# A change to a kernel

A Trainium2 kernel in raw Bass. Each change is traced through the code before it is run; then its result is given, and at the end why.

## The inputs

From the reference program:

~~~python
kernel_name = 'mk_seq_preln_d1_jaxref_r8_cb554c'
_drawn_inputs = setup_inputs
def setup_inputs(seed: int=0):
    np.random.seed(seed)
    _w = jnp.asarray
    def _L0_attn_setup():
        import jax, jax.numpy as jnp
        import numpy as np
        D_MODEL = 256
        N_HEADS = 16
        N_KV = 4
        GROUP = N_HEADS // N_KV
        D_K = D_MODEL // N_HEADS
        D_V = D_MODEL // N_KV
        THETA = 10000.0
        Q_DIM = N_HEADS * D_K
        K_DIM = N_KV * D_K
        V_DIM = N_KV * D_V
        def _apply_rope(t, sin, cos):
            half = t.shape[-1] // 2
            x1, x2 = (t[..., :half], t[..., half:])
            rot = jnp.concatenate([-x2, x1], axis=-1)
            return t * cos + rot * sin
        key = jax.random.key(seed)
        k1, k2, k3 = jax.random.split(key, 3)
        x = jax.random.normal(k1, (2, 256, D_MODEL), dtype=jnp.float32)
        W_attn = jax.random.normal(k2, (D_MODEL, Q_DIM + K_DIM + V_DIM), dtype=jnp.float32) * 0.02
        W_out = jax.random.normal(k3, (N_HEADS * D_V, D_MODEL), dtype=jnp.float32) * 0.02
        b_out = jnp.zeros((D_MODEL,), dtype=jnp.float32)
        return {'x': x, 'W_attn': W_attn, 'W_out': W_out, 'b_out': b_out}
    _L0_attn_in = _L0_attn_setup()
    def _L0_ffn_setup():
        import jax, jax.numpy as jnp
        import numpy as np
        B, S, D, E, R, TOP_K = (4, 512, 256, 6, 16, 2)
        key = jax.random.key(seed)
        ks = jax.random.split(key, 9)
        scale = 0.02
        return {'x': jax.random.normal(ks[0], (B, S, D), dtype=jnp.float32), 'W_base': jax.random.normal(ks[1], (D, D), dtype=jnp.float32) * scale, 'b_base': jax.random.normal(ks[2], (D,), dtype=jnp.float32) * scale, 'A_s': jax.random.normal(ks[3], (D, R), dtype=jnp.float32) * scale, 'B_s': jax.random.normal(ks[4], (R, D), dtype=jnp.float32) * scale, 'A_r': jax.random.normal(ks[5], (E, D, R), dtype=jnp.float32) * scale, 'B_r': jax.random.normal(ks[6], (E, R, D), dtype=jnp.float32) * scale, 'W_router': jax.random.normal(ks[7], (D, E), dtype=jnp.float32) * scale, 'b_router': jax.random.normal(ks[8], (E,), dtype=jnp.float32) * scale}
    _L0_ffn_in = _L0_ffn_setup()
    _d = {'L0_attn_x': _L0_attn_in['x'], 'L0_attn_W_attn': _L0_attn_in['W_attn'], 'L0_attn_W_out': _L0_attn_in['W_out'], 'L0_attn_b_out': _L0_attn_in['b_out'], 'L0_ffn_W_base': _L0_ffn_in['W_base'], 'L0_ffn_b_base': _L0_ffn_in['b_base'], 'L0_ffn_A_s': _L0_ffn_in['A_s'], 'L0_ffn_B_s': _L0_ffn_in['B_s'], 'L0_ffn_A_r': _L0_ffn_in['A_r'], 'L0_ffn_B_r': _L0_ffn_in['B_r'], 'L0_ffn_W_router': _L0_ffn_in['W_router'], 'L0_ffn_b_router': _L0_ffn_in['b_router']}
    _x0 = _d['L0_attn_x']
    _d['L0_attn_x'] = jax.random.normal(jax.random.fold_in(jax.random.key(seed), 1), (4, 1024, 256), dtype=_x0.dtype)
    del _x0
    return _d
def setup_inputs(seed=0):
    import zlib
    import numpy as np
    out = dict(_drawn_inputs(seed))
    spreads = {'L0_attn_b_out': (0.0, 0.718)}
    factors = {'L0_attn_W_attn': 8.0,
     'L0_attn_W_out': 8.0,
     'L0_ffn_b_base': 23.416,
     'L0_ffn_A_r': 7.5,
     'L0_ffn_B_r': 7.496,
     'L0_ffn_W_router': 8.0,
     'L0_ffn_b_router': 36.079,
     'L0_ffn_A_s': 8.0,
     'L0_ffn_B_s': 8.0}
    for name, (base, spread) in spreads.items():
        noise = np.random.default_rng([zlib.crc32(name.encode()), seed]).standard_normal(out[name].shape)
        drawn = base * np.exp(spread * noise) if base else spread * noise
        out[name] = jnp.asarray(drawn.astype(out[name].dtype))
    for name, factor in factors.items():
        out[name] = (out[name] * factor).astype(out[name].dtype)
    return out
~~~

## The kernel

This version passes the check below. Parts that the changes do not touch are left out, as marked.

~~~python
from contextlib import ExitStack, contextmanager
import concourse.bass as bass
from concourse import mybir
F32 = mybir.dt.float32
BF16 = mybir.dt.bfloat16
ALU = mybir.AluOpType
ACT = mybir.ActivationFunctionType
AX = mybir.AxisListType
P = 128
B, L, D = 4, 1024, 256
HEADS, KV = 16, 4
HPG = HEADS // KV
DK, DV = D // HEADS, D // KV
QK = HEADS * DK + KV * DK
QKV = QK + KV * DV
DC = D // P
TILES = B * L // P
TPB = L // P
HALF = TPB // 2
HT = HALF * P
GROUPS = B * KV
EPS = 1e-5
SCALE = DK ** -0.5
RUNS = ((0, 3, 0, 0), (3, 2, 1, 0), (5, 1, 2, 0))
SLOTS = 6
PARTS = 3
PC = -(-PARTS * QK // P)
PC_ROWS = PARTS * QK - (PC - 1) * P
KS = SLOTS * DK
NSH = 3
E, R, TOP_K = 6, 16, 2
NLR = R + E * R
NF = D + NLR + E
STEPS = 2 * 2 * TPB
LEAD = 24
RING = 8
NFETCH = 2 * len(RUNS) + 1
NMISC = 10
FSET = 2
SETS = TILES // FSET
FREE = 2
@contextmanager
def rounds(nc, eng, end, step, start=0):
# ... lines 44 to 46 left out
def layer_kernel(nc, x, w_attn, w_out, b_out, w_base, b_base, a_s, b_s, a_r, b_r,
# ... lines 48 to 50 left out
    with ExitStack() as ctx:
        def sb(name, shape, dt=F32):
            return ctx.enter_context(nc.sbuf_tensor(name, shape, dt))
        def sem(name):
            return ctx.enter_context(nc.semaphore(name))
        qk_dram = nc.dram_tensor("qk_parts", [B, PARTS * QK, L], BF16).ap()
        v_dram = nc.dram_tensor("v_rows", [B, KV, P, TPB * DV], F32).ap()
        xs = sb("xs", [P, TILES, D])
        wa = sb("wa", [P, DC, QKV])
        wf = sb("wf", [P, DC, NF])
# ... lines 61 to 64 left out
        id32 = sb("id32", [P, P])
        id16 = sb("id16", [P, P], BF16)
        masks_sb = sb("masks_sb", [P, E * 2 * E])
        stats = sb("stats", [P, 4, 6])
        moments = sb("moments", [P, 4, 2])
        var_eps = sb("var_eps", [P, 4])
        rstd = sb("rstd", [P, 4])
        neg_half = sb("neg_half", [P, 2])
        xhat = sb("xhat", [P, 4, D])
        xhat_t = sb("xhat_t", [P, 4, DC, P])
# ... lines 75 to 107 left out
        apart = sem("apart")
        ps = ctx.enter_context(nc.psum_tensor("ps", [P, 8, 512], F32))
# ... lines 110 to 179 left out
        with nc.Block() as block:
            @block.sync
            def _(sp):
                def load_x(hb, par):
                    sp.dma_start(xs[:, bass.ts(hb, HALF), :],
                                 x_t[:, bass.ts(hb, HALF), :]).then_inc(x_in[par], 16)
                def half_row(b, par, last=False):
                    if not last:
                        sp.wait_ge(x_in[par], 16 * (b + 1))
                        sp.sem_inc(apart, 1)
                        load_x(2 * b + par + 2, par)
                    store(sp, b, par)
                load_x(0, 0)
                sp.wait_ge(x_in[0], 16)
                load_x(1, 1)
                with rounds(nc, sp, B - 1, 1) as b:
                    half_row(b, 0)
                    half_row(b, 1)
                for par in range(2):
                    sp.wait_ge(a_stored[par], 1 + 16 * nstores)
                for i in range(2):
                    fetch(sp, i, i)
                fetch_wo(sp, 0, 0)
                half_row(B - 1, 0, last=True)
# ... lines 204 to 222 left out
                def step(b, u):
                    t = TPB * b + u
                    if isinstance(b, int) and t == -2:
                        pool.wait_ge(first_in, 16 * nfirst)
                    if exists(t + 2):
                        rotate(t + 2, (u + 2) % TPB)
                    if exists(t + 6):
                        slot = slice((u + 6) % 4, (u + 6) % 4 + 1)
                        pool.wait_ge(a_var, t + 7)
                        nc.gpsimd.tensor_tensor(rstd[:, slot], var_eps[:, slot], neg_half[:, 0:1],
                                                ALU.pow).then_inc(a_rstd, 1)
# ... lines 234 to 287 left out
            def _(act):
                def load(dst, src, done):
                    act.dma_start(dst, src).then_inc(done, 16)
                load(wa[:, :, :], w_attn.rearrange("(c p) n -> p c n", p=P), first_in)
                load(id32[:, :], ident, first_in)
# ... lines 293 to 313 left out
                def step(b, u):
                    t = TPB * b + u
                    p = u % 2
                    if exists(t):
                        par, cols = u // HALF, slice(u % HALF * P, (u % HALF + 1) * P)
                        act.wait_ge(a_partt, FREE + t + 1)
                        if u % HALF == 0:
                            act.wait_ge(a_stored[par], 1 + 16 * nstores * b)
                        bank = ps[:, bank_pt + p, :].bitcast(BF16).rearrange("p (c n) -> p c n", n=P)
                        nc.scalar.copy(parts_t[:, par, 0:PC - 1, cols], bank[:, 0:PC - 1, :]).then_inc(a_kept, 1)
                        nc.scalar.copy(parts_t[0:PC_ROWS, par, PC - 1, cols],
                                       bank[0:PC_ROWS, PC - 1, :]).then_inc(a_kept, 1)
                    if exists(t + 4):
                        act.wait_ge(a_xt, FREE + t + 5)
                        act.wait_ge(a_proj, FREE + t + 3)
                        nc.scalar.copy(xhat_t[:, p].rearrange("p c n -> p (c n)"),
                                       ps[:, bank_xt + p, 0:D]).then_inc(a_xts, 1)
                    if exists(t + 3):
                        row, v = b + (u + 3) // TPB, (u + 3) % TPB
                        vpar, vu = v // HALF, v % HALF
                        act.wait_ge(a_proj, FREE + t + 4)
                        act.wait_ge(a_rope, 3 * FREE + 3 * (t + 2))
                        nc.scalar.copy(qk[:, 1 - p, :], ps[:, bank_qk + 1 - p, 0:QK]).then_inc(a_qk, 1)
                        if vu == 0:
                            act.wait_ge(a_stored[vpar], 1 + 16 * nstores * row)
                        nc.scalar.copy(v_out[:, vpar].rearrange("p g (n e) -> p g n e", e=DV)[:, :, vu, :],
                                       ps[:, bank_v + 1 - p, 0:D].rearrange("p (g e) -> p g e", e=DV)
                                       ).then_inc(a_v, 1)
# ... lines 342 to 344 left out
            def _(pe):
# ... lines 346 to 349 left out
                def step(b, u):
                    t = TPB * b + u
                    p = u % 2
                    if exists(t):
                        pe.wait_ge(a_split, t + 1)
                        pe.wait_ge(a_kept, 2 * FREE + 2 * (t - 1))
                        bank = ps[:, bank_pt + p, :].bitcast(BF16)
                        for c in range(PC):
                            n = min(P, PARTS * QK - c * P)
                            mm = nc.tensor.transpose(bank[0:n, c * P:(c + 1) * P],
                                                     parts[:, p, c * P:c * P + n], id16[:, :])
                        mm.then_inc(a_partt, 1)
                    if exists(t + 4):
                        pe.wait_ge(a_xhat, t + 5)
                        pe.wait_ge(a_xts, FREE + t + 3)
                        for c in range(DC):
                            mm = nc.tensor.transpose(ps[:, bank_xt + p, c * P:(c + 1) * P],
                                                     xhat[:, p, c * P:(c + 1) * P], id32[:, :])
                        mm.then_inc(a_xt, 1)
                    if exists(t + 3):
                        pe.wait_ge(a_xts, FREE + t + 4)
                        pe.wait_ge(a_qk, FREE + t + 2)
                        pe.wait_ge(a_v, FREE + t + 2)
                        for bank, lo, hi in ((bank_qk, 0, QK), (bank_v, QK, QKV)):
                            for c in range(DC):
                                mm = nc.tensor.matmul(ps[:, bank + 1 - p, 0:hi - lo], xhat_t[:, 1 - p, c, :],
                                                      wa[:, c, lo:hi], start=(c == 0), stop=(c == DC - 1))
                        mm.then_inc(a_proj, 1)
                pipelined(pe, step, 4)
        b_s1 = sem("b_s1")
# ... lines 380 to 392 left out
        b_ctx = sem("b_ctx")
        bank_s1, bank_s2, bank_ctx, bank_misc = 0, 4, 6, 7
        nchain = 4
        with nc.Block() as block:
            def body(eng, step):
                for s in range(STEPS):
                    step(0, 0, s)
# ... lines 400 to 409 left out
            def projected(step, i, e, s):
                blk = s // TPB - 1
                for (half, k), shared, alone in (((0, 0), 1, 1), ((0, 1), 2, 3), ((1, 0), 5, 5), ((1, 1), 7, 7)):
                    if s % TPB == (shared if blk in (0, 2) else alone):
                        if blk >= 0:
                            step(i, e, blk, half, k, used(i, (blk, half)))
                        elif not (isinstance(i, int) and i == 0):
                            step(i - 1, 1 - e, blk + 4, half, k, used(i, (blk, half)))
            def last(i):
                return isinstance(i, int) and i == GROUPS - 1
            def s1_bank(j, qt, slots):
                return bank_s1 + 2 * (j % slots if slots == 3 else qt % 2)
            def tile_at(i, e, n):
# ... lines 423 to 426 left out
            def _(sp):
                def put_shift(i, e, pair):
                    sp.wait_ge(b_rows, 2 * i + pair + 1)
                    sp.sem_inc(apart, 1)
                    for h in range(2):
                        sp.dma_start(q3[e][KS:KS + NSH, 2 * pair + h, :],
                                     shift_rows[pair][h * NSH:(h + 1) * NSH, :]).then_inc(b_shift, 16)
                def group(i, e, first=False):
                    if not first and not last(i):
                        sp.wait_ge(b_misc, NMISC * i + 1)
                        sp.sem_inc(apart, 1)
                    if not last(i):
                        fetch_wo(sp, i + 1, 1 - e)
                    put_shift(i, e, 1)
                    if not last(i):
                        put_shift(i + 1, 1 - e, 0)
                    if not isinstance(i, int) or i + 2 < GROUPS:
                        sp.wait_ge(b_pv, RING + STEPS * (i + 1))
                        sp.sem_inc(apart, 1)
                        fetch(sp, i + 2, e)
                store(sp, B - 1, 1)
                for par in range(2):
                    sp.wait_ge(a_stored[par], 1 + 16 * nstores * B)
                put_shift(0, 0, 0)
                group(0, 0, first=True)
                with rounds(nc, sp, GROUPS - 3, 2, start=1) as i1:
                    for e in (1, 0):
                        group(i1 + (1 - e), e)
                for i in range(GROUPS - 3, GROUPS):
                    group(i, i % 2)
            @block.tensor
            def _(pe):
                pe.sem_inc(b_pv, RING)
                def scores_max(j, e, h, qt, slots=2):
                    pair_bank = s1_bank(j, qt, slots)
                    if slots == 2 or j >= slots:
                        pe.wait_ge(b_exp1, FREE + j - slots + 1)
                    for k in range(2):
                        mm = nc.tensor.matmul(ps[:, pair_bank + k, :], q3[e][0:KS, h, qt * P:(qt + 1) * P],
                                              k3[e][0:KS, k * HT:(k + 1) * HT], start=True, stop=True)
                    mm.then_inc(b_s1, 1)
                def shift_rows_t(unit, use, pair):
                    pe.wait_ge(b_parts, unit + 1)
                    pe.wait_ge(b_read, use)
                    rows = ps[0:2 * NSH, bank_misc, :].bitcast(BF16)
                    for qt in range(TPB):
                        mm = nc.tensor.transpose(rows[:, qt * P:(qt + 1) * P],
                                                 shift_parts[:, qt].rearrange("p h k -> p (h k)"), id16[:, :])
                    mm.then_inc(b_misc, 1)
                def scores(i, e, s):
                    pair, qh, kt = s // 16, s // TPB % 2, s % TPB
# ... lines 478 to 480 left out
                    for h in range(2):
                        mm = nc.tensor.matmul(ps[:, bank_s2 + h, :], k3[e][0:KS + NSH, kt * P:(kt + 1) * P],
                                              q3[e][0:KS + NSH, 2 * pair + h, qh * HT:(qh + 1) * HT],
                                              start=True, stop=True)
                    mm.then_inc(b_s2, 1)
                def context(i, e, s):
                    kt = s % TPB
# ... lines 488 to 490 left out
                    for h in range(2):
                        mm = nc.tensor.matmul(ps[h * DV:(h + 1) * DV, bank_ctx, :], vg[e][:, kt, :],
                                              probs[:, s % RING, h, :], start=(kt == 0), stop=(kt == TPB - 1))
                    mm.then_inc(b_pv, 1)
                def project(i, e, blk, half, k, use):
                    if k == 0:
# ... lines 497 to 505 left out
                    if k == 1:
                        mm.then_inc(b_misc, 1)
                def step(i, e, s):
                    ahead = tile_at(i, e, s + LEAD)
                    if ahead is not None:
                        if s == STEPS - LEAD:
                            pe.wait_ge(b_loaded[1 - e], 16 * NFETCH * ((i + 1) // 2 + 1))
                        scores_max(STEPS * i + s + LEAD, *ahead)
                    if s < STEPS - 1:
                        scores(i, e, s + 1)
                    elif not last(i):
                        scores(i + 1, 1 - e, 0)
                    context(i, e, s)
                    if s == 12:
                        shift_rows_t(2 * i + 1, used(i, "shift"), 1)
                    if s == 28 and not last(i):
                        shift_rows_t(2 * i + 2, used(i, "next shift"), 0)
                    projected(project, i, e, s)
                pe.wait_ge(b_loaded[0], 16 * NFETCH)
                for j in range(LEAD):
                    scores_max(j, 0, j // TPB, j % TPB, slots=3 if j < LEAD - 3 else 2)
                    if j == 20:
# ... lines 528 to 532 left out
            @block.scalar
            def _(act):
                act.sem_inc(b_exp1, FREE)
                def sum_exp(j, e, h, qt, slots=2):
                    pair_bank = s1_bank(j, qt, slots)
                    tile = ps[:, pair_bank:pair_bank + 2, :]
                    pair, col = h // 2, h % 2 * TPB + qt
                    act.wait_ge(b_max, j + 1)
                    nc.scalar.activation(tile, tile, ACT.Exp, bias=negm[:, pair, col:col + 1],
                                         accum_out=den[:, pair, col:col + 1]).then_inc(b_exp1, 1)
                def log_sum(unit, pair, j):
                    act.wait_ge(b_exp1, FREE + j + 1)
                    nc.scalar.activation(lnden[:, pair, :], den[:, pair, :], ACT.Ln).then_inc(b_ln, 1)
# ... lines 546 to 551 left out
                def step(i, e, s):
                    probabilities(i, s)
                    ahead = tile_at(i, e, s + LEAD - 1)
                    if ahead is not None:
                        sum_exp(STEPS * i + s + LEAD - 1, *ahead)
                    if s == 9:
                        log_sum(2 * i + 1, 1, STEPS * i + 31)
                    if s == 25 and not last(i):
                        log_sum(2 * i + 2, 0, STEPS * i + 47)
                for j in range(LEAD - 1):
                    sum_exp(j, 0, j // TPB, j % TPB, slots=3 if j < LEAD - 3 else 2)
                    if j == 16:
                        log_sum(0, 0, 15)
                body(act, step)
            @block.vector
            def _(dve):
                dve.sem_inc(b_ctx, 1)
                def row_max(j, e, h, qt, slots=2):
                    pair_bank = s1_bank(j, qt, slots)
                    pair, col = h // 2, h % 2 * TPB + qt
                    dve.wait_ge(b_s1, j + 1)
                    nc.vector.tensor_reduce(negm[:, pair, col:col + 1], ps[:, pair_bank:pair_bank + 2, :],
                                            AX.XY, ALU.max, negate=True).then_inc(b_max, 1)
                def split_shift(unit, pair):
# ... lines 576 to 579 left out
                    nc.vector.tensor_tensor(shift[:, :], negm[:, pair, :], lnden[:, pair, :],
                                            ALU.subtract).then_inc(b_chain, 1)
                    dve.wait_ge(b_chain, done + 1)
                    nc.vector.tensor_copy(out_part[0], by_head[0]).then_inc(b_chain, 1)
                    dve.wait_ge(b_chain, done + 2)
                    nc.vector.tensor_tensor(by_head[1], by_head[0], out_part[0], ALU.subtract).then_inc(b_chain, 1)
                    dve.wait_ge(b_chain, done + 3)
                    nc.vector.tensor_copy(out_part[1], by_head[1]).then_inc(b_chain, 1)
                    dve.wait_ge(b_chain, done + 4)
                    nc.vector.tensor_tensor(out_part[2], by_head[1], out_part[1], ALU.subtract).then_inc(b_parts, 1)
                def copy_rows(unit, use, pair):
                    dve.wait_ge(b_misc, use + 1)
                    nc.vector.tensor_copy(shift_rows[pair][:, :],
                                          ps[0:2 * NSH, bank_misc, :].bitcast(BF16)).then_inc(b_read, 1)
                    dve.wait_ge(b_read, use + 1)
                    dve.sem_inc(b_rows, 1)
                def keep_context(i, s):
                    pair, qh = s // 16, s // TPB % 2
                    dve.wait_ge(b_pv, RING + STEPS * i + s + 1)
                    nc.vector.tensor_copy(ctx_t[:, pair, qh * HT:(qh + 1) * HT],
                                          ps[:, bank_ctx, :]).then_inc(b_ctx, 1)
                def add_output(i, e, blk, half, k, use):
                    if k == 0:
# ... lines 603 to 605 left out
                    nc.vector.tensor_tensor(rows, rows, ps[:, bank_misc, :].rearrange("p (k d) -> p k d", k=2),
                                            ALU.add).then_inc(b_read, 1)
                def add_bias(i):
                    rows = xs[:, bass.ts(i, 2), :]
                    dve.wait_ge(b_read, used(i, (1, 0)) + 1)
                    nc.vector.tensor_tensor(rows, rows, bo_row[:, :].unsqueeze(1).to_broadcast([P, 2, D]),
                                            ALU.add).then_inc(b_bias, 1)
                def step(i, e, s):
                    ahead = tile_at(i, e, s + LEAD)
                    if s == 13:
                        copy_rows(2 * i + 1, used(i, "shift"), 1)
                    if s == 29 and not last(i):
                        copy_rows(2 * i + 2, used(i, "next shift"), 0)
                    if ahead is not None:
                        row_max(STEPS * i + s + LEAD, *ahead)
                    if s == 21:
                        add_bias(i)
                    if s == 10:
                        split_shift(2 * i + 1, 1)
                    if s == 26 and not last(i):
                        split_shift(2 * i + 2, 0)
                    if s == 24:
                        dve.wait_ge(b_bias, i + 1)
                    if s > 0:
                        projected(add_output, i, e, s - 1)
                    elif not (isinstance(i, int) and i == 0):
                        projected(add_output, i - 1, 1 - e, STEPS - 1)
                    if s % TPB == TPB - 1:
                        keep_context(i, s)
                for j in range(LEAD):
                    row_max(j, 0, j // TPB, j % TPB, slots=3 if j < LEAD - 3 else 2)
                    if j == 18:
                        split_shift(0, 0)
# ... lines 639 to 641 left out
                projected(add_output, GROUPS - 1, 1, STEPS - 1)
                for s in range(TPB):
                    projected(add_output, GROUPS, 0, s)
        c_norm = sem("c_norm")
        c_var = sem("c_var")
        c_rstd = sem("c_rstd")
        c_xhat = sem("c_xhat")
        c_xt = sem("c_xt")
        c_xts = sem("c_xts")
        c_ff = sem("c_ff")
        c_gate = sem("c_gate")
        c_shifted = sem("c_shifted")
        c_exp = sem("c_exp")
        c_wexp = sem("c_wexp")
        c_hw = sem("c_hw")
        c_ht = sem("c_ht")
        c_hts = sem("c_hts")
        c_out = sem("c_out")
        c_y = sem("c_y")
        c_stored = [sem(f"c_stored{q}") for q in range(2)]
        bank_ff, bank_cxt, bank_ht = 0, 4, 6
        ngate = 9
        with nc.Block() as block:
            def pipelined_sets(eng, step):
                for k in range(-4, 1):
                    step(k, k % 2)
                with rounds(nc, eng, SETS - 5, 2, start=1) as k1:
                    for q in (1, 0):
                        step(k1 + (1 - q), q)
                for k in range(SETS - 5, SETS + 1):
                    step(k, k % 2)
            def real(k):
                return not isinstance(k, int) or 0 <= k < SETS
            @block.sync
            def _(sp):
                for q in range(2):
                    sp.sem_inc(c_stored[q], 1)
                with rounds(nc, sp, SETS, 2) as k2:
                    for q in range(2):
                        k = k2 + q
                        sp.wait_ge(c_y, FSET * (FREE + k + 1))
                        sp.sem_inc(apart, 1)
                        sp.dma_start(out_t[:, bass.ts(k, FSET), :], y[:, q]).then_inc(c_stored[q], 16)
                for q in range(2):
                    sp.wait_ge(c_stored[q], 1 + 16 * SETS // 2)
            @block.gpsimd
            def _(pool):
                def step(k, q):
                    if real(k + 4):
                        slots = slice(FSET * q, FSET * (q + 1))
                        pool.wait_ge(c_var, k + 5)
                        nc.gpsimd.tensor_tensor(rstd[:, slots], var_eps[:, slots], neg_half[:, :],
                                                ALU.pow).then_inc(c_rstd, 1)
                pipelined_sets(pool, step)
            @block.vector
            def _(dve):
                dve.sem_inc(c_y, FSET * FREE)
                def statistics(k, q, u):
                    slot = FSET * q + u
                    nc.vector.bn_stats(stats[:, slot, :], xs[:, FSET * k + u, :]).then_inc(c_norm, 1)
                def aggregate(k, q, u):
                    slot = FSET * q + u
                    dve.wait_ge(c_norm, 2 * FSET * k + FSET + u)
                    dve.sem_inc(apart, 1)
                    nc.vector.bn_aggr(moments[:, slot, :], stats[:, slot, :]).then_inc(c_norm, 1)
                def variance(k, q):
                    slots = slice(FSET * q, FSET * (q + 1))
                    dve.wait_ge(c_norm, 2 * FSET * (k + 1))
                    nc.vector.tensor_scalar(var_eps[:, slots], moments[:, slots, 1], EPS, None,
                                            ALU.add).then_inc(c_var, 1)
                def norm(k, q, u):
                    slot = FSET * q + u
                    if u == 0:
                        dve.wait_ge(c_rstd, k + 1)
                        dve.wait_ge(c_xt, FREE + k - 1)
                    nc.vector.tensor_scalar(xhat[:, slot, :], xs[:, FSET * k + u, :], moments[:, slot, 0:1],
                                            rstd[:, slot:slot + 1], ALU.subtract, ALU.mult).then_inc(c_xhat, 1)
                def add_paths(k, q, u):
                    dve.wait_ge(c_out, FSET * (FREE + k) + u + 1)
                    if u == 0:
                        dve.wait_ge(c_stored[q], 1 + 16 * (k // 2))
                    nc.vector.tensor_tensor(y[:, q, u, :], xs[:, FSET * k + u, :],
                                            ps[:, bank_ff + FSET * q + u, 0:D], ALU.add).then_inc(c_y, 1)
                def step(k, q):
                    ff = ps[:, bank_ff + FSET * q:bank_ff + FSET * (q + 1), :]
# ... lines 727 to 729 left out
                    if real(k):
                        dve.wait_ge(c_ff, FREE + k + 1)
                        nc.vector.tensor_tensor(lg[:, q], ff[:, :, D + NLR:NF],
                                                br_row[:, :].unsqueeze(1).to_broadcast(wide),
                                                ALU.add).then_inc(c_gate, 1)
                    if real(k + 4):
                        statistics(k + 4, q, 0)
                    if real(k):
                        dve.wait_ge(c_gate, done + 1)
                        nc.vector.tensor_reduce(lmax[:, q], lg[:, q], AX.X, ALU.max).then_inc(c_gate, 1)
                    if real(k + 4):
                        statistics(k + 4, q, 1)
                    if real(k):
                        dve.wait_ge(c_gate, done + 2)
                        nc.vector.tensor_tensor(lexp[:, q], lg[:, q], lmax[:, q].unsqueeze(2).to_broadcast(wide),
                                                ALU.subtract).then_inc(c_shifted, 1)
                    if real(k + 4):
                        aggregate(k + 4, q, 0)
                        aggregate(k + 4, q, 1)
                    if real(k - 1):
                        add_paths(k - 1, 1 - q, 0)
                    if real(k):
                        dve.wait_ge(c_exp, k + 1)
                        nc.vector.tensor_reduce(lsum[:, q], lexp[:, q], AX.X, ALU.add).then_inc(c_gate, 1)
                    if real(k - 1):
                        add_paths(k - 1, 1 - q, 1)
                    if real(k + 4):
                        variance(k + 4, q)
                    if real(k):
                        dve.wait_ge(c_gate, done + 3)
                        nc.vector.reciprocal(linv[:, q], lsum[:, q]).then_inc(c_gate, 1)
                        dve.wait_ge(c_gate, done + 4)
                        nc.vector.tensor_tensor(gates[:, q], lexp[:, q],
                                                linv[:, q].unsqueeze(2).to_broadcast(wide),
                                                ALU.mult).then_inc(c_gate, 1)
                    if real(k + 3):
                        norm(k + 3, 1 - q, 0)
                    if real(k):
                        dve.wait_ge(c_gate, done + 5)
                        other = gates[:, q].unsqueeze(2).to_broadcast(pairs)
                        own = gates[:, q].unsqueeze(3).to_broadcast(pairs)
                        nc.vector.tensor_tensor(above[:, q, :, :, 0, :], other, own, ALU.is_ge).then_inc(c_gate, 1)
                        nc.vector.tensor_tensor(above[:, q, :, :, 1, :], other, own, ALU.is_gt).then_inc(c_gate, 1)
                    if real(k + 3):
                        norm(k + 3, 1 - q, 1)
                    if real(k):
                        dve.wait_ge(c_ht, FREE + k - 1)
                        nc.vector.tensor_copy(hw[:, q, :, 0:R], h_shared).then_inc(c_hw, 1)
                        dve.wait_ge(c_gate, done + 7)
                        both = above[:, q].rearrange("p f e c j -> p f (e c j)")
                        nc.vector.tensor_tensor(both, both, masks_sb[:, :].unsqueeze(1).to_broadcast(
                            [P, FSET, E * 2 * E]), ALU.mult).then_inc(c_gate, 1)
                        dve.wait_ge(c_gate, done + 8)
                        nc.vector.tensor_reduce(rank[:, q], above[:, q].rearrange("p f e c j -> p f e (c j)"),
                                                AX.X, ALU.add).then_inc(c_gate, 1)
                        dve.wait_ge(c_gate, done + 9)
                        nc.vector.scalar_tensor_tensor(out=wexp[:, q], in0=rank[:, q], scalar=float(TOP_K),
                                                       in1=gates[:, q], op0=ALU.is_lt,
                                                       op1=ALU.mult).then_inc(c_wexp, 1)
                        dve.wait_ge(c_wexp, k + 1)
                        nc.vector.tensor_tensor(hw[:, q, :, R:NLR].rearrange("p f (e r) -> p f e r", r=R),
                                                h_routed.rearrange("p f (e r) -> p f e r", r=R),
                                                wexp[:, q].unsqueeze(3).to_broadcast([P, FSET, E, R]),
                                                ALU.mult).then_inc(c_hw, 1)
                pipelined_sets(dve, step)
            @block.scalar
            def _(act):
                act.sem_inc(c_xts, FREE)
                act.sem_inc(c_hts, FREE)
                def step(k, q):
                    if real(k - 1):
                        act.wait_ge(c_ht, FREE + k)
                        act.wait_ge(c_out, FSET * (FREE + k - 2))
                        nc.scalar.copy(hw_t[:, 1 - q].rearrange("p f n -> p (f n)"),
                                       ps[0:NLR + 1, bank_ht + 1 - q, 0:FSET * P]).then_inc(c_hts, 1)
                    if real(k):
                        act.wait_ge(c_shifted, k + 1)
                        nc.scalar.activation(lexp[:, q], lexp[:, q], ACT.Exp).then_inc(c_exp, 1)
                    if real(k + 2):
                        act.wait_ge(c_xt, FREE + k + 3)
                        act.wait_ge(c_ff, FREE + k + 1)
                        nc.scalar.copy(xhat_t[:, FSET * q:FSET * (q + 1)].rearrange("p f c n -> p (f c n)"),
                                       ps[:, bank_cxt + q, :]).then_inc(c_xts, 1)
                pipelined_sets(act, step)
            @block.tensor
            def _(pe):
                pe.sem_inc(c_xt, FREE)
                pe.sem_inc(c_ff, FREE)
                pe.sem_inc(c_ht, FREE)
                pe.sem_inc(c_out, FSET * FREE)
                def step(k, q):
                    if real(k - 1):
                        pe.wait_ge(c_hw, 2 * k)
                        pe.wait_ge(c_hts, FREE + k - 2)
                        for f in range(FSET):
                            mm = nc.tensor.transpose(ps[0:NLR + 1, bank_ht + 1 - q, f * P:(f + 1) * P],
                                                     hw[:, 1 - q, f, :], id32[:, :])
                        mm.then_inc(c_ht, 1)
                    if real(k + 2):
                        pe.wait_ge(c_xhat, FSET * (k + 3))
                        pe.wait_ge(c_xts, FREE + k + 1)
                        for u in range(FSET):
                            for c in range(DC):
                                mm = nc.tensor.transpose(
                                    ps[:, bank_cxt + q, (u * DC + c) * P:(u * DC + c + 1) * P],
                                    xhat[:, FSET * q + u, c * P:(c + 1) * P], id32[:, :])
                        mm.then_inc(c_xt, 1)
                    if real(k - 1):
                        pe.wait_ge(c_hts, FREE + k)
                        for f in range(FSET):
                            mm = nc.tensor.matmul(ps[:, bank_ff + FSET * (1 - q) + f, 0:D], hw_t[:, 1 - q, f, :],
                                                  wlr[:, :], start=False, stop=True, skip_group_check=True)
                            mm.then_inc(c_out, 1)
                    if real(k + 1):
                        pe.wait_ge(c_xts, FREE + k + 2)
                        for u in range(FSET):
                            pe.wait_ge(c_y, FSET * (FREE + k - 1) + u + 1)
                            for c in range(DC):
                                mm = nc.tensor.matmul(ps[:, bank_ff + FSET * (1 - q) + u, 0:NF],
                                                      xhat_t[:, FSET * (1 - q) + u, c, :],
                                                      wf[:, c, :], start=(c == 0), stop=(c == DC - 1))
                        mm.then_inc(c_ff, 1)
                pipelined_sets(pe, step)
_INS = ['L0_attn_x', 'L0_attn_W_attn', 'L0_attn_W_out', 'L0_attn_b_out', 'L0_ffn_W_base', 'L0_ffn_b_base',
        'L0_ffn_A_s', 'L0_ffn_B_s', 'L0_ffn_A_r', 'L0_ffn_B_r', 'L0_ffn_W_router', 'L0_ffn_b_router']
def kernel(**inputs):
# ... lines 856 to 865 left out
    before = _np.tril(_np.ones((E, E), f32), -1)
# ... lines 867 to 871 left out
    for name, a in [(n, _np.ascontiguousarray(inputs[n])) for n in _INS] + list(consts.items()):
        arrays[f"in_{name}_dram"] = a
        args.append(nc.dram_tensor(f"in_{name}_dram", a.shape, _mybir.dt.from_np(a.dtype), kind="ExternalInput").ap())
    args.append(nc.dram_tensor("out_0_dram", (B, L, D), F32, kind="ExternalOutput").ap())
# ... lines 876 to 879 left out
~~~

## The check

Each version is built for the chip and then run in the instruction-level simulator with its race detector on. The run must end, and the outputs must be finite and agree with the reference within bounds. A version can fail by a data race, a semaphore race, a deadlock, NaN or inf, wrong values, a read of memory that it has not written, or a refusal by the build. The simulator fills memory that was never written with NaN and refuses most reads of bytes that still belong to an earlier tile.

## Change 1, to the kernel above

~~~diff
--- before.py
+++ after.py
@@ -393,6 +393,65 @@
         b_ctx = sem("b_ctx")
         bank_s1, bank_s2, bank_ctx, bank_misc = 0, 4, 6, 7
         nchain = 4
+        c_norm = sem("c_norm")
+        c_var = sem("c_var")
+        c_rstd = sem("c_rstd")
+        c_xhat = sem("c_xhat")
+        c_xt = sem("c_xt")
+        c_xts = sem("c_xts")
+        c_ff = sem("c_ff")
+        c_gate = sem("c_gate")
+        c_shifted = sem("c_shifted")
+        c_exp = sem("c_exp")
+        c_wexp = sem("c_wexp")
+        c_hw = sem("c_hw")
+        c_ht = sem("c_ht")
+        c_hts = sem("c_hts")
+        c_out = sem("c_out")
+        c_y = sem("c_y")
+        c_stored = [sem(f"c_stored{q}") for q in range(2)]
+        bank_cxt, bank_ht, bank_ff = 0, 2, 4
+        ngate = 9
+        def real(k):
+            return not isinstance(k, int) or 0 <= k < SETS
+        def set_statistics(dve, k, q, u):
+            slot = FSET * q + u
+            nc.vector.bn_stats(stats[:, slot, :], xs[:, FSET * k + u, :]).then_inc(c_norm, 1)
+        def set_aggregate(dve, k, q, u):
+            slot = FSET * q + u
+            dve.wait_ge(c_norm, 2 * FSET * k + FSET + u)
+            dve.sem_inc(apart, 1)
+            nc.vector.bn_aggr(moments[:, slot, :], stats[:, slot, :]).then_inc(c_norm, 1)
+        def set_variance(dve, k, q):
+            slots = slice(FSET * q, FSET * (q + 1))
+            dve.wait_ge(c_norm, 2 * FSET * (k + 1))
+            nc.vector.tensor_scalar(var_eps[:, slots], moments[:, slots, 1], EPS, None,
+                                    ALU.add).then_inc(c_var, 1)
+        def set_norm(dve, k, q, u):
+            slot = FSET * q + u
+            if u == 0:
+                dve.wait_ge(c_rstd, k + 1)
+                dve.wait_ge(c_xt, FREE + k - 1)
+            nc.vector.tensor_scalar(xhat[:, slot, :], xs[:, FSET * k + u, :], moments[:, slot, 0:1],
+                                    rstd[:, slot:slot + 1], ALU.subtract, ALU.mult).then_inc(c_xhat, 1)
+        def set_rstd(pool, k, q):
+            slots = slice(FSET * q, FSET * (q + 1))
+            pool.wait_ge(c_var, k + 1)
+            nc.gpsimd.tensor_tensor(rstd[:, slots], var_eps[:, slots], neg_half[:, :],
+                                    ALU.pow).then_inc(c_rstd, 1)
+        def set_copy(act, k, q):
+            act.wait_ge(c_xt, FREE + k + 1)
+            act.wait_ge(c_ff, FREE + k - 1)
+            nc.scalar.copy(xhat_t[:, FSET * q:FSET * (q + 1)].rearrange("p f c n -> p (f c n)"),
+                           ps[:, bank_cxt + q, :]).then_inc(c_xts, 1)
+        def set_transpose(pe, k, q):
+            pe.wait_ge(c_xhat, FSET * (k + 1))
+            pe.wait_ge(c_xts, FREE + k - 1)
+            for u in range(FSET):
+                for c in range(DC):
+                    mm = nc.tensor.transpose(ps[:, bank_cxt + q, (u * DC + c) * P:(u * DC + c + 1) * P],
+                                             xhat[:, FSET * q + u, c * P:(c + 1) * P], id32[:, :])
+            mm.then_inc(c_xt, 1)
         with nc.Block() as block:
             def body(eng, step):
                 for s in range(STEPS):
@@ -454,9 +513,16 @@
                         group(i1 + (1 - e), e)
                 for i in range(GROUPS - 3, GROUPS):
                     group(i, i % 2)
+            @block.gpsimd
+            def _(pool):
+                for k in range(4):
+                    set_rstd(pool, k, k % 2)
             @block.tensor
             def _(pe):
                 pe.sem_inc(b_pv, RING)
+                for done in (c_xt, c_ff, c_ht):
+                    pe.sem_inc(done, FREE)
+                pe.sem_inc(c_out, FSET * FREE)
                 def scores_max(j, e, h, qt, slots=2):
                     pair_bank = s1_bank(j, qt, slots)
                     if slots == 2 or j >= slots:
@@ -521,6 +587,9 @@
                     if s == 28 and not last(i):
                         shift_rows_t(2 * i + 2, used(i, "next shift"), 0)
                     projected(project, i, e, s)
+                    if last(i) and s in (18, 22):
+                        k = (s - 18) // 4
+                        set_transpose(pe, k, k)
                 pe.wait_ge(b_loaded[0], 16 * NFETCH)
                 for j in range(LEAD):
                     scores_max(j, 0, j // TPB, j % TPB, slots=3 if j < LEAD - 3 else 2)
@@ -533,6 +602,8 @@
             @block.scalar
             def _(act):
                 act.sem_inc(b_exp1, FREE)
+                for done in (c_xts, c_hts):
+                    act.sem_inc(done, FREE)
                 def sum_exp(j, e, h, qt, slots=2):
                     pair_bank = s1_bank(j, qt, slots)
                     tile = ps[:, pair_bank:pair_bank + 2, :]
@@ -558,6 +629,9 @@
                         log_sum(2 * i + 1, 1, STEPS * i + 31)
                     if s == 25 and not last(i):
                         log_sum(2 * i + 2, 0, STEPS * i + 47)
+                    if last(i) and s in (20, 24):
+                        k = (s - 20) // 4
+                        set_copy(act, k, k)
                 for j in range(LEAD - 1):
                     sum_exp(j, 0, j // TPB, j % TPB, slots=3 if j < LEAD - 3 else 2)
                     if j == 16:
@@ -566,6 +640,7 @@
             @block.vector
             def _(dve):
                 dve.sem_inc(b_ctx, 1)
+                dve.sem_inc(c_y, FSET * FREE)
                 def row_max(j, e, h, qt, slots=2):
                     pair_bank = s1_bank(j, qt, slots)
                     pair, col = h // 2, h % 2 * TPB + qt
@@ -632,6 +707,16 @@
                         projected(add_output, i - 1, 1 - e, STEPS - 1)
                     if s % TPB == TPB - 1:
                         keep_context(i, s)
+                    if last(i) and s in (10, 14, 18, 22):
+                        k = (s - 10) // 4
+                        for u in range(FSET):
+                            set_statistics(dve, k, k % 2, u)
+                        for u in range(FSET):
+                            set_aggregate(dve, k, k % 2, u)
+                        set_variance(dve, k, k % 2)
+                        if k > 0:
+                            for u in range(FSET):
+                                set_norm(dve, k - 1, (k - 1) % 2, u)
                 for j in range(LEAD):
                     row_max(j, 0, j // TPB, j % TPB, slots=3 if j < LEAD - 3 else 2)
                     if j == 18:
@@ -642,36 +727,14 @@
                 projected(add_output, GROUPS - 1, 1, STEPS - 1)
                 for s in range(TPB):
                     projected(add_output, GROUPS, 0, s)
-        c_norm = sem("c_norm")
-        c_var = sem("c_var")
-        c_rstd = sem("c_rstd")
-        c_xhat = sem("c_xhat")
-        c_xt = sem("c_xt")
-        c_xts = sem("c_xts")
-        c_ff = sem("c_ff")
-        c_gate = sem("c_gate")
-        c_shifted = sem("c_shifted")
-        c_exp = sem("c_exp")
-        c_wexp = sem("c_wexp")
-        c_hw = sem("c_hw")
-        c_ht = sem("c_ht")
-        c_hts = sem("c_hts")
-        c_out = sem("c_out")
-        c_y = sem("c_y")
-        c_stored = [sem(f"c_stored{q}") for q in range(2)]
-        bank_ff, bank_cxt, bank_ht = 0, 4, 6
-        ngate = 9
         with nc.Block() as block:
             def pipelined_sets(eng, step):
-                for k in range(-4, 1):
-                    step(k, k % 2)
+                step(0, 0)
                 with rounds(nc, eng, SETS - 5, 2, start=1) as k1:
                     for q in (1, 0):
                         step(k1 + (1 - q), q)
                 for k in range(SETS - 5, SETS + 1):
                     step(k, k % 2)
-            def real(k):
-                return not isinstance(k, int) or 0 <= k < SETS
             @block.sync
             def _(sp):
                 for q in range(2):
@@ -688,34 +751,10 @@
             def _(pool):
                 def step(k, q):
                     if real(k + 4):
-                        slots = slice(FSET * q, FSET * (q + 1))
-                        pool.wait_ge(c_var, k + 5)
-                        nc.gpsimd.tensor_tensor(rstd[:, slots], var_eps[:, slots], neg_half[:, :],
-                                                ALU.pow).then_inc(c_rstd, 1)
+                        set_rstd(pool, k + 4, q)
                 pipelined_sets(pool, step)
             @block.vector
             def _(dve):
-                dve.sem_inc(c_y, FSET * FREE)
-                def statistics(k, q, u):
-                    slot = FSET * q + u
-                    nc.vector.bn_stats(stats[:, slot, :], xs[:, FSET * k + u, :]).then_inc(c_norm, 1)
-                def aggregate(k, q, u):
-                    slot = FSET * q + u
-                    dve.wait_ge(c_norm, 2 * FSET * k + FSET + u)
-                    dve.sem_inc(apart, 1)
-                    nc.vector.bn_aggr(moments[:, slot, :], stats[:, slot, :]).then_inc(c_norm, 1)
-                def variance(k, q):
-                    slots = slice(FSET * q, FSET * (q + 1))
-                    dve.wait_ge(c_norm, 2 * FSET * (k + 1))
-                    nc.vector.tensor_scalar(var_eps[:, slots], moments[:, slots, 1], EPS, None,
-                                            ALU.add).then_inc(c_var, 1)
-                def norm(k, q, u):
-                    slot = FSET * q + u
-                    if u == 0:
-                        dve.wait_ge(c_rstd, k + 1)
-                        dve.wait_ge(c_xt, FREE + k - 1)
-                    nc.vector.tensor_scalar(xhat[:, slot, :], xs[:, FSET * k + u, :], moments[:, slot, 0:1],
-                                            rstd[:, slot:slot + 1], ALU.subtract, ALU.mult).then_inc(c_xhat, 1)
                 def add_paths(k, q, u):
                     dve.wait_ge(c_out, FSET * (FREE + k) + u + 1)
                     if u == 0:
@@ -733,19 +772,19 @@
                                                 br_row[:, :].unsqueeze(1).to_broadcast(wide),
                                                 ALU.add).then_inc(c_gate, 1)
                     if real(k + 4):
-                        statistics(k + 4, q, 0)
+                        set_statistics(dve, k + 4, q, 0)
                     if real(k):
                         dve.wait_ge(c_gate, done + 1)
                         nc.vector.tensor_reduce(lmax[:, q], lg[:, q], AX.X, ALU.max).then_inc(c_gate, 1)
                     if real(k + 4):
-                        statistics(k + 4, q, 1)
+                        set_statistics(dve, k + 4, q, 1)
                     if real(k):
                         dve.wait_ge(c_gate, done + 2)
                         nc.vector.tensor_tensor(lexp[:, q], lg[:, q], lmax[:, q].unsqueeze(2).to_broadcast(wide),
                                                 ALU.subtract).then_inc(c_shifted, 1)
                     if real(k + 4):
-                        aggregate(k + 4, q, 0)
-                        aggregate(k + 4, q, 1)
+                        set_aggregate(dve, k + 4, q, 0)
+                        set_aggregate(dve, k + 4, q, 1)
                     if real(k - 1):
                         add_paths(k - 1, 1 - q, 0)
                     if real(k):
@@ -754,7 +793,7 @@
                     if real(k - 1):
                         add_paths(k - 1, 1 - q, 1)
                     if real(k + 4):
-                        variance(k + 4, q)
+                        set_variance(dve, k + 4, q)
                     if real(k):
                         dve.wait_ge(c_gate, done + 3)
                         nc.vector.reciprocal(linv[:, q], lsum[:, q]).then_inc(c_gate, 1)
@@ -763,7 +802,7 @@
                                                 linv[:, q].unsqueeze(2).to_broadcast(wide),
                                                 ALU.mult).then_inc(c_gate, 1)
                     if real(k + 3):
-                        norm(k + 3, 1 - q, 0)
+                        set_norm(dve, k + 3, 1 - q, 0)
                     if real(k):
                         dve.wait_ge(c_gate, done + 5)
                         other = gates[:, q].unsqueeze(2).to_broadcast(pairs)
@@ -771,7 +810,7 @@
                         nc.vector.tensor_tensor(above[:, q, :, :, 0, :], other, own, ALU.is_ge).then_inc(c_gate, 1)
                         nc.vector.tensor_tensor(above[:, q, :, :, 1, :], other, own, ALU.is_gt).then_inc(c_gate, 1)
                     if real(k + 3):
-                        norm(k + 3, 1 - q, 1)
+                        set_norm(dve, k + 3, 1 - q, 1)
                     if real(k):
                         dve.wait_ge(c_ht, FREE + k - 1)
                         nc.vector.tensor_copy(hw[:, q, :, 0:R], h_shared).then_inc(c_hw, 1)
@@ -794,8 +833,6 @@
                 pipelined_sets(dve, step)
             @block.scalar
             def _(act):
-                act.sem_inc(c_xts, FREE)
-                act.sem_inc(c_hts, FREE)
                 def step(k, q):
                     if real(k - 1):
                         act.wait_ge(c_ht, FREE + k)
@@ -806,17 +843,19 @@
                         act.wait_ge(c_shifted, k + 1)
                         nc.scalar.activation(lexp[:, q], lexp[:, q], ACT.Exp).then_inc(c_exp, 1)
                     if real(k + 2):
-                        act.wait_ge(c_xt, FREE + k + 3)
-                        act.wait_ge(c_ff, FREE + k + 1)
-                        nc.scalar.copy(xhat_t[:, FSET * q:FSET * (q + 1)].rearrange("p f c n -> p (f c n)"),
-                                       ps[:, bank_cxt + q, :]).then_inc(c_xts, 1)
+                        set_copy(act, k + 2, q)
                 pipelined_sets(act, step)
             @block.tensor
             def _(pe):
-                pe.sem_inc(c_xt, FREE)
-                pe.sem_inc(c_ff, FREE)
-                pe.sem_inc(c_ht, FREE)
-                pe.sem_inc(c_out, FSET * FREE)
+                def first_products(k, q):
+                    pe.wait_ge(c_xts, FREE + k + 1)
+                    for u in range(FSET):
+                        pe.wait_ge(c_y, FSET * (FREE + k - 2) + u + 1)
+                        for c in range(DC):
+                            mm = nc.tensor.matmul(ps[:, bank_ff + FSET * q + u, 0:NF],
+                                                  xhat_t[:, FSET * q + u, c, :],
+                                                  wf[:, c, :], start=(c == 0), stop=(c == DC - 1))
+                    mm.then_inc(c_ff, 1)
                 def step(k, q):
                     if real(k - 1):
                         pe.wait_ge(c_hw, 2 * k)
@@ -826,14 +865,7 @@
                                                      hw[:, 1 - q, f, :], id32[:, :])
                         mm.then_inc(c_ht, 1)
                     if real(k + 2):
-                        pe.wait_ge(c_xhat, FSET * (k + 3))
-                        pe.wait_ge(c_xts, FREE + k + 1)
-                        for u in range(FSET):
-                            for c in range(DC):
-                                mm = nc.tensor.transpose(
-                                    ps[:, bank_cxt + q, (u * DC + c) * P:(u * DC + c + 1) * P],
-                                    xhat[:, FSET * q + u, c * P:(c + 1) * P], id32[:, :])
-                        mm.then_inc(c_xt, 1)
+                        set_transpose(pe, k + 2, q)
                     if real(k - 1):
                         pe.wait_ge(c_hts, FREE + k)
                         for f in range(FSET):
@@ -841,14 +873,8 @@
                                                   wlr[:, :], start=False, stop=True, skip_group_check=True)
                             mm.then_inc(c_out, 1)
                     if real(k + 1):
-                        pe.wait_ge(c_xts, FREE + k + 2)
-                        for u in range(FSET):
-                            pe.wait_ge(c_y, FSET * (FREE + k - 1) + u + 1)
-                            for c in range(DC):
-                                mm = nc.tensor.matmul(ps[:, bank_ff + FSET * (1 - q) + u, 0:NF],
-                                                      xhat_t[:, FSET * (1 - q) + u, c, :],
-                                                      wf[:, c, :], start=(c == 0), stop=(c == DC - 1))
-                        mm.then_inc(c_ff, 1)
+                        first_products(k + 1, 1 - q)
+                first_products(0, 0)
                 pipelined_sets(pe, step)
 _INS = ['L0_attn_x', 'L0_attn_W_attn', 'L0_attn_W_out', 'L0_attn_b_out', 'L0_ffn_W_base', 'L0_ffn_b_base',
         'L0_ffn_A_s', 'L0_ffn_B_s', 'L0_ffn_A_r', 'L0_ffn_B_r', 'L0_ffn_W_router', 'L0_ffn_b_router']
~~~

### Trace

1. Hunks in order.
   - Before block b: the `c_*` semaphores move up. Banks become `bank_cxt, bank_ht, bank_ff = 0, 2, 4`. The helpers `set_statistics`, `set_aggregate`, `set_variance`, `set_norm`, `set_rstd`, `set_copy` and `set_transpose` are defined, with `real`.
   - Block b gets a gpsimd stream: `set_rstd` for k = 0..3.
   - PE, ACT and DVE of block b take over the initial `FREE` increments.
   - In the last group (i = 15) PE transposes at s = 18, 22, ACT copies at s = 20, 24, and DVE does statistics at s = 10, 14, 18, 22.
   - Block c: `pipelined_sets` starts at `step(0, 0)` instead of k = -4. Bodies become helper calls, and PE calls `first_products(0, 0)` first.

2. Is every prologue operation still done exactly once? The old steps -4..-1 gave statistics, aggregate, variance and rstd for sets 0..3, norm for 0..2, transpose and copy for 0..1, and first products for 0.
   - New DVE at s = 10, 14, 18, 22: k = 0, 1, 2, 3, with norm k-1 = 0, 1, 2. Pool: 0..3. PE: transposes 0, 1. ACT: copies 0, 1. Then `first_products(0, 0)`.
   - `step(0, 0)` goes on with statistics 4, norm 3, transpose 2, copy 2 and products 1. The sets join without gap or repeat.

3. Do the shifted helper indices keep their wait values? `set_copy(k+2)` waits `c_xt` FREE+k+3 and `c_ff` FREE+k+1, as before. `set_transpose(k+2)` waits `c_xhat` 2(k+3) and `c_xts` FREE+k+1. `first_products(k+1)` waits `c_xts` FREE+k+2 and `c_y` FSET*(FREE+k-1)+u+1. All equal the removed lines.

4. Are banks 0 and 1 still used by the score tiles when PE transposes into them at s = 18 and 22?
   - `bank_s1` is 0, each pair taking banks 0-1 or 2-3. The lead is 24, so tile 31 of group 15 is issued at s = 7. The last `row_max` is at s = 7 and the last `sum_exp` at ACT s = 8. `tile_at` is partly unseen, but the tail must end there, since group 16 does not exist.
   - `log_sum(31, 1, STEPS*15+31)` at ACT s = 9 waits `b_exp1` FREE+512, which is every exponential complete; each of those waited for its `b_max`.
   - The wait of `split_shift` on `b_ln` is among left-out lines, but it reads `lnden` and ends in `b_parts`. PE at s = 12 waits `b_parts >= unit + 1` for that unit in `shift_rows_t`.
   - Even apart from that unseen line, ACT's probabilities at s ≥ 9 come after the `b_exp1` wait in its queue, and PE's contexts up to s = 18 consume them. Their exact waits are left out. The printed log_sum, split and `b_parts` chain suggests the order.
   - The other users in block b are banks 4-5 (`bank_s2 + h`), 6 and 7, so a same-bank collision of the kind the Trainium skill describes does not arise.

5. Are xs tiles 0..7 final at DVE s = 10 of group 15? Sets 0..3 read tiles 0..7. `add_bias(i)` touches tiles 2i and 2i+1, so tiles 0..7 are done in groups 0..3, and `b_bias >= i + 1` is waited at s = 24 of each. Batch 0's projections are groups 0..3, the last block running into group 4. The row index in `add_output` is left out, but the group order and `GROUPS = B * KV` put group 15 on batch 3. Later `b_read` waits on DVE cover those adds. Bias at s = 21 of group 15 goes to tiles 30 and 31.

6. Count `c_norm` by hand. k = 0: two statistics give 2; aggregate 0 waits 2, giving 3; aggregate 1 waits 3, giving 4; variance waits 4. k = 3: statistics reach 14, aggregates wait 14 and 15, variance waits 16. In block c, set 4 starts from 16 and waits 18, 19, 20. The old interleaving raises the same counter in the same order.

7. Do slots collide? Set 2 reuses slots 0, 1.
   - `var_eps` slots 0, 1 are rewritten by variance 2 at s = 18; Pool's read for set 0 finished before norm 0 at s = 14, which waited `c_rstd >= 1`.
   - `rstd` slots 0, 1 are rewritten after `c_var >= 3`, raised by a DVE operation behind norm 0; VectorE's queue is strict FIFO, and the Trainium skill says its next operation starts only when the pipe has emptied. Moments slots are rewritten by `set_aggregate` of set 2 behind its wait `c_norm >= 10`, raised by set 2's statistics, which are DVE operations behind norm 0.
   - `xhat` slots 0, 1: norm 2 at s = 22 waits `c_xt >= 3`, that is 2 plus transpose 0.
   - `xhat_t` copies 0 and 1 take slots 0..3. Copy 2 in block c waits `c_ff >= 3`, which is `first_products(0, 0)`.
   - Bank 0 is rewritten by transpose 2 only after `c_xts >= 3`, copy 0.

8. Can the new cross-engine waits close a cycle?
   - DVE s = 14 waits Pool rstd 0, which waits variance 0 of s = 10.
   - PE s = 18 waits norm 0 of s = 14. PE s = 22 waits norm 1 of s = 18, which waits variance 1 of s = 14.
   - DVE s = 22 waits PE s = 18. ACT s = 20 and 24 wait PE s = 18 and 22.
   - Going back: PE s = 18 needs scores buffers and probabilities up to 18, and `keep_context` of s = 15. PE s = 22 needs probabilities up to 22, before ACT's block at 24. `add_output` at DVE s lags PE by one step. Every edge points to an earlier step, so no cycle among printed lines.

9. Semaphore waits met by more than one increment? `c_xt`, `c_ff`, `c_ht` and `c_out` get their base from PE before PE's own later increments. `c_xts` and `c_hts` come from ACT alone, `c_y` from DVE alone. Norms 0 and 1 need `c_xt` 1 and 2, supplied by the base. `apart` is raised by SP and DVE together, but no printed wait uses it. The semaphore total is unchanged.

10. Do the new banks fit in block c? cxt uses 0-1, ht 2-3, ff 4-7 with `bank_ff + FSET * q + u` at most 7. They are disjoint. `first_products` uses `start=(c == 0)`, clearing its own bank, and the low-rank product accumulates on bits set by it. NF = 256+112+6 = 374 columns fits 512.

11. Operands and names: Pool touches only SBUF (`rstd`, `var_eps`, `neg_half`), legal. `id32` and `neg_half` were in use in block a. `k` inside the block b steps is local. `last(i)` is true only for the integer 15, so nothing lands in a runtime loop. Hidden SBUF names at lines 75-107 could not be checked for sharing; all printed ones are separate `sb` tensors.

12. Weighing: no fault found. The riskiest new access is PE's transpose into bank 0 at s = 18 after the score exponentials; `act.wait_ge(b_exp1, FREE + j + 1)` in `log_sum`, followed through `b_parts` to PE at s = 12, orders it. The forecast is a pass, with residual doubt from left-out waits.

Verdict before the run: it passes the check (chance of passing: 86 in 100).

### Result

The version passed the check.

## Why change 1 passed

A near version failed with a data race:

~~~text
PsumBankConflict: PSUM bank conflict (core 0): PE WRITE(ps) and the earlier DVE READ(ps) both use PSUM bank 4, partitions 0-31, and nothing orders them: the earlier instruction is DVE instruction #1231 and engine PE is only synchronized with DVE instructions through #1230.
Prior Instruction I-5406 : DVE TensorTensor wait:S[c_ff]>=3 out=[dt.float32@lg_set:[[24, 128], [1, 12]]] in=[dt.float32@ps_set+2416:[[4096, 128], [512, 2], [1, 6]], dt.float32@br_row_set:[[6, 128], [0, 2], [1, 6]]] op=AluOpType.add  update:S[c_gate]++1
[cut]
~~~

From that version to this one:

~~~diff
--- before.py
+++ after.py
@@ -848,7 +848,4 @@
             @block.tensor
             def _(pe):
-                pe.sem_inc(c_xt, FREE)
-                pe.sem_inc(c_ff, FREE)
-                pe.sem_inc(c_ht, FREE)
                 def first_products(k, q):
                     pe.wait_ge(c_xts, FREE + k + 1)
~~~

The likeliest break is the moved base of the counters. Block b now has `for done in (c_xt, c_ff, c_ht): pe.sem_inc(done, FREE)`, and this version removes the same three increments from the PE stream of block c. So `c_ff` stands at 2 until `first_products(0, 0)` ends with `mm.then_inc(c_ff, 1)`. DVE's wait for set 0, `dve.wait_ge(c_ff, FREE + k + 1)`, asks for 3 and is met only by that product.

The near version kept both sets of increments. There `c_ff` reaches 4 from the two bases alone, so the wait for 3 no longer stands for a finished product. Its message shows this read: `wait:S[c_ff]>=3` on DVE, at `ps_set+2416`, which is 4 x 512 + 256 + 112, the router columns of bank 4. PE then writes bank 4 with DVE known only through #1230, while the read is #1231. The write is likely that of `first_products(0, 0)`, whose `c_y` waits ask for 1 and 2 and are met by the base of 4.

The deciding rule comes from the code: each wait on `c_xt`, `c_ff` or `c_ht` counts one base of `FREE` plus one increment per set. The conflict itself comes from the message, and the Trainium skill's PSUM page agrees that two engines must not touch one bank and quadrant together. No chip run was made.

The trace in hindsight. The forecast was right. Step 9 decided it, taking the base "from PE before PE's own later increments", though it never counted that base as given only once.

False words:
- Step 4, "each pair taking banks 0-1 or 2-3": with `slots == 3` the early tiles also take banks 4-5.
- Step 4, "ACT's probabilities at s ≥ 9 come after": `probabilities(i, s)` opens the step, so only s ≥ 10 does.
- Step 7, "its next operation starts only when the pipe has emptied": the Trainium skill's Vector page says one that is not held starts earlier.
- Step 8, "Every edge points to an earlier step": some stay within one step, as `keep_context(i, s)` waits for `b_pv` from PE's `context` of the same s. No printed edge points to a later step, and the printed ones between engines within one step run from PE to DVE, so the finding of no cycle stands.

Steps 4, 5 and 8 rested partly on left-out lines of `split_shift`, `add_output`, `scores` and `probabilities`. The pass settles those doubts for the simulator only.

To carry over. When work and its semaphores' starting increments move to an earlier block, add up every increment of each counter across both blocks, and check that the first consumer's wait for a finished product still needs the first real producer.
